# A change to a kernel

A Trainium2 kernel in raw Bass. Each change is traced through the code before it is run; then its result is given, and at the end why.

## The inputs

From the reference program:

~~~python
kernel_name = 'mk_adaln_ffn_d1_seqx_r4_8bed85'
~~~

The reference program's inputs, by name, type and shape:

~~~text
x: float32 [64, 64, 1024]
cond_128: float32 [64, 128]
fside_S_0: float32 [64]
L0_cond_weight: float32 [64, 16, 9]
L0_cond_c_weight: float32 [64, 128]
L0_ffn_gate: float32 [8, 16]
L0_ffn_kernel: float32 [1024, 1024]
L0_ffn_bias: float32 [1024]
L0_ffn_lora_A: float32 [16, 32, 1024]
L0_ffn_lora_B: float32 [16, 1024, 32]
L0_ffn_lora_A_shared: float32 [32, 1024]
L0_ffn_lora_B_shared: float32 [1024, 32]
~~~

## The kernel

This version passes the check below.

~~~python
import numpy as np
import concourse.bass as bass
from concourse import mybir
from contextlib import ExitStack
F32 = mybir.dt.float32
F32R = mybir.dt.float32r
ALU = mybir.AluOpType
ACT = mybir.ActivationFunctionType
AX = mybir.AxisListType
P = 128
NS, C, L = 64, 64, 1024
D = 1024
G, CG, TAPS = 4, 16, 9
CD = 128
NL, R = 16, 32
NB = 8
SB = NS // NB
J = 8
CH, CL = 4, 4
MB = L // J + 1
HALO = TAPS // 2
KC = 8
R8, RQ = 8, R // 8
STACK = 3 * R
ROWS = STACK + 2
PAD = J - 1
WIN = 2 * J
XM = [0, 17, 33, 49, 66, 82, 98, 114, MB]
XC = len(XM) - 1
XH = 4
XSPLIT = XM[XH]
SMALL = [0, NB, NB + G, NB + G + NS, NB + G + NS + C]
FIRST = ((0, 0), (1, 0), (0, 1), (1, 1))
ORDER = ((0, 0), (0, 1), (1, 0), (1, 1))
CT = 4
NP = MB // 2
FT = 6
SUM, EVEN, ODD = range(3)
def adaln_ffn(nc, x, x_rows, x_first, small, conv_w, kern, bias, lora_a, lora_b, shared, out):
    b_scratch = nc.dram_tensor("b_scratch", [2, NB, R, D], F32, kind="Internal").ap()
    x_t = x.rearrange("n (g co) l -> g n co l", g=G)
    out_t = out.rearrange("n (g co) l -> g n co l", g=G)
    la_v = lora_a.rearrange("n (r q) l -> (n r) q l", q=RQ)
    lb_v = lora_b.rearrange("n (o8 ol) r -> (n o8) (ol r)", o8=R8)
    bias_v = bias.rearrange("(o8 oh ol) -> oh o8 ol", o8=R8, oh=2)
    ctx = ExitStack()
    with ctx:
        def sb(name, shape, dt=F32):
            return ctx.enter_context(nc.sbuf_tensor(name, shape, dt))
        def ps(name, shape):
            return ctx.enter_context(nc.psum_tensor(name, shape, F32))
        def sem(name):
            return ctx.enter_context(nc.semaphore(name))
        def early(*specs):
            with ExitStack() as own:
                return [own.enter_context(nc.sbuf_tensor(*s)) for s in specs]
        w_hi = sb("w_hi", [P, KC, D], F32R)
        w_raw, = early(("w_raw", [P, KC, D], F32))
        w_lo = sb("w_lo", [P, KC, D], F32R)
        y_hi0, y_lo0 = sb("y_hi0", [P, 2, KC, P], F32R), sb("y_lo0", [P, 2, KC, P], F32R)
        z_all, as_st, bs_st = early(("z_all", [C, WIN, CG, J], F32), ("as_st", [P, KC, P], F32R), ("bs_st", [P, D], F32R))
        y_hi1, y_lo1 = sb("y_hi1", [P, 2, KC, P], F32R), sb("y_lo1", [P, 2, KC, P], F32R)
        sh_in, bias_nat, bias_hi, bias_lo = early(("sh_in", [P, D], F32), ("bias_nat", [16, 64], F32),
                                                 ("bias_hi", [16, 64], F32R), ("bias_lo", [16, 64], F32R))
        _, t01_raw = early(("res_front3", [P, 2, D], F32), ("t01_raw", [P, G, J, CG], F32))
        _, be_raw = early(("res_front", [P, 2, D], F32), ("be_raw", [P, RQ, 512], F32))
        _, be_lo = early(("res_front2", [P, 2, D], F32), ("be_lo", [P, RQ, 512], F32R))
        res = sb("res", [P, G, D])
        la, = early(("la", [P, RQ, L], F32))
        be_hi, = early(("be_hi", [P, RQ, 512], F32R))
        xd_hi, xd_lo = sb("xd_hi", [P, 2, NP, SB], F32R), sb("xd_lo", [P, 2, NP, SB], F32R)
        ax_st, ax_sum = sb("ax_st", [P, 2 * P], F32R), sb("ax_sum", [R, 2 * P])
        a_cur = sb("a_cur", [P, KC, 2, R], F32R)
        t01_hi = sb("t01_hi", [P, G, J, CG], F32R)
        t01_kept, = early(("t01_kept", [P, G, J, CG], F32))
        t01_lo = sb("t01_lo", [P, G, J, CG], F32R)
        lb, = early(("lb", [P, 2, 2048], F32))
        x_in = sb("x_in", [P, CL, L + 2 * HALO])
        x_tr = sb("x_tr", [P, MB + 1, SB, G])
        x_hi, x_lo = sb("x_hi", [P, 2, 2, NP + 1, SB], F32R), sb("x_lo", [P, 2, 2, NP + 1, SB], F32R)
        t_hi, t_lo = sb("t_hi", [P, G, WIN, CG], F32R), sb("t_lo", [P, G, WIN, CG], F32R)
        y_add, y_stage = sb("y_add", [P, 2, 512]), sb("y_stage", [P, 2, 512])
        w_pad, w_nat, cw_rep, sm, diag = early(
            ("w_pad", [C, CG, PAD + TAPS + PAD], F32), ("w_nat", [C, CG * TAPS], F32), ("cw_rep", [P, G, J, CG], F32),
            ("sm", [P, SMALL[-1]], F32), ("diag", [P, R8], F32))
        a_eff = sb("a_eff", [P, NB, KC, R])
        b_cur = sb("b_cur", [P, D], F32R)
        ctx_all = sb("ctx_all", [P, G, NS])
        ident, gmix = early(("ident", [P, P], F32), ("gmix", [P, NB, R8], F32))
        xd = sb("xd", [P, NP, SB])
        y_hi, y_lo = (y_hi0, y_hi1), (y_lo0, y_lo1)
        main = [ps(f"main{i}", [P, D]) for i in range(2)]
        conv = [ps(f"conv{i}", [P, 512]) for i in range(2)]
        spare = ps("spare", [P, 512])
        rank = ps("rank", [P, 512])
        ident_ready, halo_zero, pad_done = sem("ident_ready"), sem("halo_zero"), sem("pad_done")
        cw_in, small_in, shared_in = sem("cw_in"), sem("small_in"), sem("shared_in")
        bias_in, bias_put = sem("bias_in"), sem("bias_put")
        x_second_in = sem("x_second_in")
        x_first_in = [sem(f"x_first_in{i}") for i in range(2)]
        kern_in = [sem(f"kern_in{ma}") for ma in range(4)]
        la_in, lb_in = [sem(f"la_in{q}") for q in range(RQ)], sem("lb_in")
        z_done, t_tr, thi_done, tlo_done = sem("z_done"), sem("t_tr"), sem("thi_done"), sem("tlo_done")
        cwrep_done, ctx_mm, ctx_done = sem("cwrep_done"), sem("ctx_mm"), sem("ctx_done")
        diag_done, gmix_done, bs_hi, bs_lo = sem("diag_done"), sem("gmix_done"), sem("bs_hi"), sem("bs_lo")
        as_hi, as_lo = sem("as_hi"), sem("as_lo")
        bias_split, ones_put = sem("bias_split"), sem("ones_put")
        w_mm, w_sum, whi_done, wlo_done = sem("w_mm"), sem("w_sum"), sem("whi_done"), sem("wlo_done")
        a_mm, a_done, b_mm, b_turned = sem("a_mm"), sem("a_done"), sem("b_mm"), sem("b_turned")
        be_hid, be_lod, b_first = sem("be_hid"), sem("be_lod"), sem("b_first")
        be_out = [sem(f"be_out{i}") for i in range(2)]
        x0_hi, x0_lo, x0_pool, y0_lo = sem("x0_hi"), sem("x0_lo"), sem("x0_pool"), sem("y0_lo")
        t01_copied, t01_sum, t01_split = sem("t01_copied"), sem("t01_sum"), sem("t01_split")
        x_loaded, xt_done, xd_done, xhi_done, xlo_done = sem("x_loaded"), sem("xt_done"), sem("xd_done"), sem("xhi_done"), sem("xlo_done")
        conv_ready, conv_free = sem("conv_ready"), sem("conv_free")
        y_turned, yhi_done, ylo_done = sem("y_turned"), sem("yhi_done"), sem("ylo_done")
        ahi_done, acur_done, b_loaded = sem("ahi_done"), sem("acur_done"), sem("b_loaded")
        ax_ready, ax_half, ax_summed = sem("ax_ready"), sem("ax_half"), sem("ax_summed")
        axhi_done, axlo_done = sem("axhi_done"), sem("axlo_done")
        tile_done, main_free = sem("tile_done"), sem("main_free")
        res_in = [sem(f"res_in{g}") for g in range(G)]
        stored = [sem(f"stored{g}") for g in range(G)]
        block = ctx.enter_context(nc.Block())
        def y_part(y, h, t, mh):
            return y[h][:, t, 4 * mh:4 * mh + 4, :].rearrange("p k s -> p (k s)")
        def y_parity(y, h, t, e):
            return y[h][:, t].rearrange("p (i e l) s -> p e i (l s)", i=2, e=2)[:, e]
        def y_staged(e):
            return y_stage[:, e, :].rearrange("p (i f) -> p i f", i=2)
        def x_raw(g, i0=0, i1=NP + 1):
            return x_tr[:, 2 * i0:2 * i1, :, g].rearrange("p (i e) n -> p e i n", e=2)
        def x_block(e, i0, g):
            return x_tr[:, 2 * i0 + e:2 * i0 + e + 2 * NP - 1:2, :, g]
        def x_half(half):
            return ((0, XSPLIT // 2), (XSPLIT // 2, NP + 1))[half]
        def x_part(t, half):
            i0, i1 = x_half(half)
            return t[:, :, i0:i1, :]
        def a_row(b):
            return a_eff[:, bass.ds(b, 1), :, :].rearrange("p a k (q r) -> p (a k) q r", q=RQ)
        def a_part(i):
            return a_cur[:, :, i, :].rearrange("p k (r q) -> p k q r", q=RQ)
        def b_half(n):
            return b_cur[0:ROWS, :].rearrange("p (oh o8 ol) -> p o8 oh ol", oh=2, o8=R8)[:, 4 * n:4 * n + 4]
        def last_part(q):
            return (main[1][:, 512:768], main[0][:, 0:256])[q - 2]
        def small_part(i):
            return sm[:, SMALL[i]:SMALL[i + 1]]
        def w_bank(m):
            return (spare, rank)[m % 2][:, :]
        def f_bank(part):
            return (conv[0], conv[1], spare)[part][:, :]
        def a_out(q):
            return main[1][:, (q % 2) * 512:(q % 2 + 1) * 512].rearrange("p (b k m) -> p b k m", b=2, m=32)
        def load_first(eng, half):
            m0, m1 = ((0, XSPLIT), (XSPLIT, MB))[half]
            eng.dma_start(x_tr[:, m0:m1, :, :].rearrange("p m n g -> p (m n g)"),
                          x_first[0, :, m0 * SB * G:m1 * SB * G]).then_inc(x_first_in[half], 16)
        def load_la(eng, q):
            eng.dma_start(la[:, q, :], la_v[:, q, :]).then_inc(la_in[q], 16)
        def load_w(eng, ma):
            eng.dma_start(w_raw[:, 2 * ma:2 * ma + 2, :].rearrange("p j d -> p (j d)"), kern[ma]).then_inc(kern_in[ma], 16)
        @block.sync
        def _(sp):
            sp.dma_start(sm[:, :], small).then_inc(small_in, 16)
            load_la(sp, 0)
            load_first(sp, 0)
            load_la(sp, 1)
            sp.dma_start(sh_in[0:2 * R, :], shared).then_inc(shared_in, 16)
            for q in range(2, RQ):
                load_la(sp, q)
            load_w(sp, 0)
            load_w(sp, 1)
            load_first(sp, 1)
            for oh in range(2):
                sp.dma_start(bias_nat[oh * 8:(oh + 1) * 8, :], bias_v[oh]).then_inc(bias_in, 16)
            load_w(sp, 2)
            load_w(sp, 3)
            sp.dma_start(lb[:, :, :].rearrange("p h f -> p (h f)"), lb_v).then_inc(lb_in, 16)
            sp.wait_ge(bias_split, 2)
            for i, t in enumerate((bias_hi, bias_lo)):
                sp.dma_start(b_cur[STACK + i:STACK + i + 1, :].bitcast(F32), t[:, :].bitcast(F32)).then_inc(bias_put, 16)
            def load_res(b, g):
                sp.dma_start(res[:, g, :], x_t[g, bass.ds(b * SB, SB)]).then_inc(res_in[g], 16)
            def load_x(b):
                sp.dma_start(x_in[:, :, HALO:HALO + L], x_rows[bass.ds(b, 1)].rearrange("b p c l -> (b p) c l")).then_inc(x_loaded, 16)
            def load_b(b):
                for q, part in enumerate((0, 1, 0)):
                    sp.dma_start(b_cur[q * R:(q + 1) * R, :].bitcast(F32).rearrange("r (a d) -> r a d", a=1),
                                 b_scratch[part, bass.ds(b, 1), :, :].rearrange("a r d -> r a d")).then_inc(b_loaded, 16)
            def store(b, g):
                sp.wait_ge(main_free, b * G + (g + 1))
                put(b, g)
            def put(b, g):
                sp.dma_start(out_t[g, bass.ds(b * SB, SB)], res[:, g, :]).then_inc(stored[g], 16)
            sp.wait_ge(as_lo, 1)
            sp.wait_ge(bs_lo, 1)
            sp.wait_ge(as_hi, 2)
            sp.wait_ge(bs_hi, 2)
            load_res(0, 0)
            sp.wait_ge(bias_put, 32)
            load_res(0, 1)
            sp.wait_ge(xlo_done, 2)
            sp.dma_start(x_tr[:, 0:MB, :, :].rearrange("p m n g -> p (m n g)"), x_first[1]).then_inc(x_second_in, 16)
            sp.wait_ge(b_mm, RQ)
            sp.wait_ge(halo_zero, 3)
            sp.wait_ge(be_hid, 1)
            sp.wait_ge(be_lod, 1)
            for oh in range(2):
                for q, part in enumerate((be_hi, be_lo, be_hi)):
                    sp.dma_start(b_cur[q * R:(q + 1) * R, oh * 512:(oh + 1) * 512].bitcast(F32),
                                 part[oh * 64:oh * 64 + R, 0, :].bitcast(F32)).then_inc(b_first, 16)
            for i, (part, split) in enumerate(((be_hi, be_hid), (be_lo, be_lod))):
                sp.wait_ge(split, RQ)
                for oh in range(2):
                    for bq in range(2):
                        row = oh * 64 + bq * R
                        sp.dma_start(b_scratch[i, bq * 4:(bq + 1) * 4, :, oh * 512:(oh + 1) * 512].rearrange("b r d -> r b d"),
                                     part[row:row + R, :, :].bitcast(F32)).then_inc(be_out[i], 16)
            sp.wait_ge(b_first, 96)
            sp.wait_ge(be_out[0], 64)
            sp.wait_ge(be_out[1], 64)
            load_res(0, 2)
            load_res(0, 3)
            def turns(b, more_x=True, more_res=True):
                sp.wait_ge(main_free, b * G + 1)
                if not (isinstance(b, int) and b == 0):
                    sp.wait_ge(stored[3], b * 16)
                    load_res(b, 3)
                put(b, 0)
                if more_x:
                    if not (isinstance(b, int) and b == 0):
                        sp.wait_ge(xt_done, b * XC)
                    load_x(b + 2)
                store(b, 1)
                if more_res:
                    sp.wait_ge(stored[0], (b + 1) * 16)
                    load_res(b + 1, 0)
                store(b, 2)
                if more_res:
                    sp.wait_ge(stored[1], (b + 1) * 16)
                    load_res(b + 1, 1)
            def begin(b):
                sp.wait_ge(tile_done, b * G)
                load_b(b)
                store(b - 1, 3)
                sp.wait_ge(stored[2], b * 16)
                load_res(b, 2)
            turns(0)
            with sp.Fori(1, NB - 2) as b:
                begin(b)
                turns(b)
            begin(NB - 2)
            turns(NB - 2, more_x=False)
            begin(NB - 1)
            turns(NB - 1, more_x=False, more_res=False)
            for n, part in enumerate((slice(0, 512), slice(512, 768), slice(768, 1024))):
                sp.wait_ge(main_free, NB * G + n)
                sp.dma_start(out_t[G - 1, (NB - 1) * SB:NB * SB, :, part], res[:, G - 1, part]).then_inc(stored[G - 1], 16)
            for g in range(G):
                sp.wait_ge(stored[g], 16 * (NB + 2 * (g == G - 1)))
        @block.gpsimd
        def _(pool):
            nc.gpsimd.memset(ident[:, :], 0.0).then_inc(ident_ready, 1)
            pool.wait_ge(ident_ready, 1)
            nc.gpsimd.affine_select(out=ident[:, :], in_=ident[:, :], compare_op=ALU.not_equal, fill=1.0,
                                    base=0, pattern=[[-1, P]], channel_multiplier=1).then_inc(ident_ready, 1)
            def x_first_low(half):
                pool.wait_ge(x0_hi, 2 * half + 2)
                nc.gpsimd.tensor_tensor(x_part(x_lo[:, 1], half), x_raw(1, *x_half(half)),
                                        x_part(x_hi[:, 1], half).bitcast(F32), ALU.subtract).then_inc(x0_pool, 1)
            x_first_low(0)
            def x_low_second(t):
                pool.wait_ge(xhi_done, t + 1)
                nc.gpsimd.tensor_tensor(x_lo[:, t], x_raw(2 + t), x_hi[:, t].bitcast(F32),
                                        ALU.subtract).then_inc(xlo_done, 1)
            def x_low(u, h, t):
                pool.wait_ge(xhi_done, u * 4 + (2 * t - 5))
                nc.gpsimd.tensor_tensor(xd_lo[:, t], xd[:, :, :], xd_hi[:, t].bitcast(F32), ALU.subtract).then_inc(xlo_done, 1)
                pool.wait_ge(xhi_done, u * 4 + (2 * t - 4))
                nc.gpsimd.tensor_tensor(x_lo[:, t, :, 0:NP], x_raw(2 * h + t, 0, NP), x_hi[:, t, :, 0:NP].bitcast(F32),
                                        ALU.subtract).then_inc(xlo_done, 1)
            def y_low_first(i):
                t, mh = FIRST[i]
                pool.wait_ge(yhi_done, i + 1)
                nc.gpsimd.tensor_tensor(y_part(y_lo, 0, t, mh), y_stage[:, i % 2, :],
                                        y_part(y_hi, 0, t, mh).bitcast(F32), ALU.subtract).then_inc(y0_lo, 1)
            def y_low_second(i):
                t, mh = ORDER[i]
                pool.wait_ge(yhi_done, CT + i + 1)
                nc.gpsimd.tensor_tensor(y_part(y_lo, 1, t, mh), y_stage[:, i % 2, :],
                                        y_part(y_hi, 1, t, mh).bitcast(F32), ALU.subtract).then_inc(ylo_done, 1)
            def y_low(u, h, i):
                t, e = i // 2, i % 2
                pool.wait_ge(yhi_done, u * CT + (i + 1))
                nc.gpsimd.tensor_tensor(y_parity(y_lo, h, t, e), y_staged(e),
                                        y_parity(y_hi, h, t, e).bitcast(F32), ALU.subtract).then_inc(ylo_done, 1)
            def w_low(k):
                pool.wait_ge(whi_done, k + 1)
                nc.gpsimd.tensor_tensor(w_lo[:, k, :], w_raw[:, k, :], w_hi[:, k, :].bitcast(F32),
                                        ALU.subtract).then_inc(wlo_done, 1)
            def a_low(b):
                pool.wait_ge(ahi_done, b + 1)
                nc.gpsimd.tensor_tensor(a_part(1), a_row(b), a_part(0).bitcast(F32), ALU.subtract).then_inc(acur_done, 1)
            def be_low(b4):
                pool.wait_ge(be_hid, b4 + 1)
                nc.gpsimd.tensor_tensor(be_lo[:, b4, :], be_raw[:, b4, :], be_hi[:, b4, :].bitcast(F32),
                                        ALU.subtract).then_inc(be_lod, 1)
            y_low_first(0)
            y_low_first(1)
            w_low(0)
            w_low(1)
            w_low(2)
            pool.wait_ge(bias_split, 1)
            nc.gpsimd.tensor_tensor(bias_lo[:, :], bias_nat[:, :], bias_hi[:, :].bitcast(F32),
                                    ALU.subtract).then_inc(bias_split, 1)
            x_first_low(1)
            w_low(3)
            y_low_first(2)
            x_low_second(0)
            y_low_first(3)
            w_low(4)
            w_low(5)
            x_low_second(1)
            w_low(6)
            a_low(0)
            be_low(0)
            w_low(7)
            be_low(1)
            y_low_second(0)
            y_low_second(1)
            y_low_second(2)
            be_low(2)
            be_low(3)
            y_low_second(3)
            def unit(b, h, y=True, low=True):
                u = b * 2 + h
                for t in range(2):
                    if y:
                        y_low(u + 1, 1 - h, 2 * t)
                        y_low(u + 1, 1 - h, 2 * t + 1)
                    if low and h == 1 and t == 0:
                        a_low(b + 1)
                    if low:
                        x_low(u + 2, h, t)
            x_low(2, 0, 0)
            x_low(2, 0, 1)
            unit(0, 1)
            with pool.Fori(1, NB - 1) as b:
                unit(b, 0)
                unit(b, 1)
            unit(NB - 1, 0, low=False)
        @block.scalar
        def _(act):
            act.dma_start(w_nat[:, :], conv_w.rearrange("o c k -> o (c k)")).then_inc(cw_in, 16)
            def shared_high(q):
                row, at = ((0, R), (2 * R, 0))[q]
                nc.scalar.activation(as_st[row:row + R, :, :].rearrange("p k m -> p (k m)"), sh_in[0:R, :], ACT.Copy).then_inc(as_hi, 1)
                nc.scalar.activation(bs_st[at:at + R, :], sh_in[R:2 * R, :], ACT.Copy).then_inc(bs_hi, 1)
            for w in range(2):
                act.wait_ge(t_tr, w + 1)
                nc.scalar.activation(t_hi[:, :, w * J:(w + 1) * J, :].rearrange("p g s c -> p s g c"),
                                     main[0][:, w * 512:(w + 1) * 512].rearrange("p (s g c) -> p s g c", s=J, g=G),
                                     ACT.Copy).then_inc(thi_done, 1)
            def x_first_high(half):
                act.wait_ge(x_first_in[half], 16)
                if half:
                    act.wait_ge(halo_zero, 1)
                for t in range(2):
                    nc.scalar.activation(x_part(x_hi[:, t], half), x_raw(t, *x_half(half)), ACT.Copy).then_inc(x0_hi, 1)
            x_first_high(0)
            act.wait_ge(shared_in, 16)
            shared_high(0)
            shared_high(1)
            act.wait_ge(tlo_done, 2)
            nc.scalar.activation(t01_raw[:, :, :, :].rearrange("p g s c -> p s g c"),
                                 main[0][:, 512:1024].rearrange("p (s g c) -> p s g c", s=J, g=G), ACT.Copy).then_inc(t01_copied, 1)
            def y_high_first(u, i, order):
                t, mh = order[i]
                act.wait_ge(y_turned, u * CT + i + 1)
                nc.scalar.activation(y_part(y_hi, u, t, mh), y_stage[:, i % 2, :], ACT.Copy).then_inc(yhi_done, 1)
            def y_high(u, h, i):
                t, e = i // 2, i % 2
                act.wait_ge(y_turned, u * CT + (i + 1))
                nc.scalar.activation(y_parity(y_hi, h, t, e), y_staged(e), ACT.Copy).then_inc(yhi_done, 1)
            def x_high(u, h, t):
                if isinstance(u, int) and u == 2:
                    act.wait_ge(conv_ready, 2 * CT)
                    act.wait_ge(b_first, 96)
                    act.wait_ge(be_out[0], 64)
                    act.wait_ge(be_lod, RQ)
                else:
                    act.wait_ge(conv_ready, u * FT + (3 * t - 7))
                act.wait_ge(xd_done, u * 4 + (2 * t - 7))
                nc.scalar.activation(xd_hi[:, t], xd[:, :, :], ACT.Copy).then_inc(xhi_done, 1)
                act.wait_ge(xd_done, u * 4 + (2 * t - 6))
                nc.scalar.activation(x_hi[:, t, :, 0:NP], x_raw(2 * h + t, 0, NP), ACT.Copy).then_inc(xhi_done, 1)
            def w_high(k):
                act.wait_ge(w_sum, 2 * k + 2)
                nc.scalar.activation(w_hi[:, k, :], w_raw[:, k, :], ACT.Copy).then_inc(whi_done, 1)
            def a_high(b):
                nc.scalar.activation(a_part(0), a_row(b), ACT.Copy).then_inc(ahi_done, 1)
            def ax_high(u):
                act.wait_ge(ax_ready, u + 1)
                nc.scalar.activation(ax_sum[:, :], rank[R:2 * R, 0:2 * P], ACT.Copy).then_inc(ax_half, 1)
                act.wait_ge(ax_summed, u + 1)
                for q in range(2):
                    nc.scalar.activation(ax_st[q * R:(q + 1) * R, :], ax_sum[:, :], ACT.Copy).then_inc(axhi_done, 1)
            def x_high_second(t):
                act.wait_ge(conv_ready, t + 3)
                nc.scalar.activation(x_hi[:, t], x_raw(2 + t), ACT.Copy).then_inc(xhi_done, 1)
            y_high_first(0, 0, FIRST)
            y_high_first(0, 1, FIRST)
            w_high(0)
            w_high(1)
            w_high(2)
            x_first_high(1)
            act.wait_ge(bias_in, 32)
            nc.scalar.activation(bias_hi[:, :], bias_nat[:, :], ACT.Copy).then_inc(bias_split, 1)
            w_high(3)
            act.wait_ge(a_done, RQ)
            a_high(0)
            act.wait_ge(a_mm, RQ)
            act.wait_ge(t01_sum, 1)
            nc.scalar.activation(t01_hi[:, :, :, :], t01_raw[:, :, :, :], ACT.Copy).then_inc(t01_split, 1)
            nc.scalar.activation(t01_kept[:, :, :, :], t01_raw[:, :, :, :], ACT.Copy).then_inc(t01_split, 1)
            y_high_first(0, 2, FIRST)
            x_high_second(0)
            w_high(4)
            y_high_first(0, 3, FIRST)
            w_high(5)
            x_high_second(1)
            w_high(6)
            act.wait_ge(b_turned, RQ)
            for b4 in range(RQ):
                nc.scalar.activation(be_hi[:, b4, :], be_raw[:, b4, :], ACT.Copy).then_inc(be_hid, 1)
            w_high(7)
            act.wait_ge(w_mm, 2 * KC)
            y_high_first(1, 0, ORDER)
            y_high_first(1, 1, ORDER)
            ax_high(0)
            y_high_first(1, 2, ORDER)
            def unit(b, h, y=True, low=True, rank_first=True):
                u = b * 2 + h
                for t in range(2):
                    if y:
                        y_high(u + 1, 1 - h, 2 * t)
                        y_high(u + 1, 1 - h, 2 * t + 1)
                    if t == 0 and rank_first:
                        ax_high(u)
                        if low and h == 1:
                            a_high(b + 1)
                    if low:
                        x_high(u + 2, h, t)
            y_high_first(1, 3, ORDER)
            x_high(2, 0, 0)
            ax_high(1)
            a_high(1)
            x_high(2, 0, 1)
            unit(0, 1, rank_first=False)
            with act.Fori(1, NB - 1) as b:
                unit(b, 0)
                unit(b, 1)
            unit(NB - 1, 0, low=False)
            unit(NB - 1, 1, y=False, low=False)
        @block.vector
        def _(dve):
            nc.vector.memset(w_pad[:, :, 0:PAD], 0.0).then_inc(pad_done, 1)
            nc.vector.memset(w_pad[:, :, PAD + TAPS:], 0.0).then_inc(pad_done, 1)
            nc.vector.memset(x_tr[:, MB:, :, :], 0.0).then_inc(halo_zero, 1)
            dve.wait_ge(ident_ready, 2)
            nc.vector.tensor_reduce(diag[:, :], ident[:, :].rearrange("p (n r) -> p r n", r=R8), AX.X, ALU.add).then_inc(diag_done, 1)
            dve.wait_ge(small_in, 16)
            nc.vector.tensor_copy(cw_rep[:, :, :, :], small_part(3).rearrange("p (g c) -> p g c", g=G)
                                  .unsqueeze(2).broadcast_to([P, G, J, CG])).then_inc(cwrep_done, 1)
            dve.wait_ge(diag_done, 1)
            nc.vector.tensor_tensor(gmix[:, :, :], diag[:, :].unsqueeze(1).broadcast_to([P, NB, R8]),
                                    small_part(0).unsqueeze(2).broadcast_to([P, NB, R8]), ALU.mult).then_inc(gmix_done, 1)
            dve.wait_ge(cw_in, 16)
            nc.vector.tensor_copy(w_pad[:, :, PAD:PAD + TAPS], w_nat[:, :].rearrange("o (c k) -> o c k", k=TAPS)).then_inc(pad_done, 1)
            dve.wait_ge(pad_done, 3)
            wide = PAD + TAPS + PAD
            nc.vector.tensor_copy(z_all[:, :, :, :], bass.AP(w_pad[:, :, :].tensor, 0, [[CG * wide, C], [1, WIN], [wide, CG], [1, J]])
                                  ).then_inc(z_done, 1)
            def t_low(w):
                dve.wait_ge(thi_done, w + 1)
                part = t_hi[:, :, w * J:(w + 1) * J, :].rearrange("p g s c -> p s g c")
                nc.vector.tensor_tensor(t_lo[:, :, w * J:(w + 1) * J, :].rearrange("p g s c -> p s g c"),
                                        main[0][:, w * 512:(w + 1) * 512].rearrange("p (s g c) -> p s g c", s=J, g=G),
                                        part.bitcast(F32), ALU.subtract).then_inc(tlo_done, 1)
            def x_turn(b, c):
                m0, m1 = XM[c], XM[c + 1]
                blocks = x_in[:, :, :].rearrange("p c (m j) -> p m c j", j=J)[:, m0:m1]
                nc.vector.transpose(x_tr[:, m0:m1, :, :].rearrange("p m n g -> p m (n g)"), blocks).then_inc(xt_done, 1)
            def x_turns(b, c0, c1):
                if c0 == 0:
                    dve.wait_ge(x_loaded, b * 16 - 16)
                    dve.wait_ge(xlo_done, b * 8 - 6)
                for c in range(c0, c1):
                    x_turn(b, c)
            def y_tile(b, h, i, order=ORDER, first=False):
                u = b * 2 + h
                t, mh = order[i]
                dve.wait_ge(conv_ready, u * CT + (i + 1))
                if not (first and i < 2):
                    dve.wait_ge(y_turned, u * CT + (i - 1))
                term = ctx_all[:, 2 * h + t, bass.ds(b * SB, SB)].unsqueeze(1).broadcast_to([P, 64, SB])
                nc.vector.tensor_tensor(y_add[:, i % 2, :].rearrange("p (m n) -> p m n", n=SB),
                                        conv[i % 2][:, :].rearrange("p (m n) -> p m n", n=SB),
                                        term, ALU.add).then_inc(conv_free, 1)
                if first and i >= 2:
                    dve.wait_ge(y0_lo, i - 1)
                elif not first and isinstance(u, int) and u == 1 and i < 2:
                    dve.wait_ge(y0_lo, i + 3)
                elif not first:
                    dve.wait_ge(ylo_done, u * CT + (i - 1 - CT))
                dve.wait_ge(conv_free, u * CT + (i + 1))
                nc.vector.transpose(y_stage[:, i % 2, :].rearrange("p (a l n c) -> p a n l c", a=2, l=2, n=SB),
                                    y_add[:, i % 2, :].rearrange("p (a m n) -> p a n m", a=2, n=SB)).then_inc(y_turned, 1)
            def x_diff(u, b, h, t, between=None):
                g = 2 * h + t
                if isinstance(b, int) and b == 1:
                    dve.wait_ge(x_second_in, 16)
                else:
                    dve.wait_ge(xt_done, (b - 1) * XC)
                dve.wait_ge(xlo_done, u * 4 + (2 * t - 7))
                nc.vector.tensor_tensor(xd[:, :, :], x_block(0, 1, g), x_block(1, 0, g), ALU.subtract).then_inc(xd_done, 1)
                if between is not None:
                    ax_steps(between)
                dve.wait_ge(xd_done, u * 4 + (2 * t - 7))
                nc.vector.tensor_tensor(x_block(0, 0, g), x_block(0, 0, g), x_block(1, 0, g), ALU.subtract).then_inc(xd_done, 1)
            def y_pair(b, h, t):
                u = b * 2 + h
                at = 3 * t - 4
                term = ctx_all[:, 2 * h + t, bass.ds(b * SB, SB)].unsqueeze(1).broadcast_to([P, NP, SB])
                dve.wait_ge(conv_ready, u * FT + (at + 1))
                dve.wait_ge(y_turned, u * CT + 2 * t)
                nc.vector.tensor_tensor(y_add[:, 1, :].rearrange("p (m n) -> p m n", n=SB),
                                        f_bank(SUM).rearrange("p (m n) -> p m n", n=SB), term, ALU.add).then_inc(conv_free, 1)
                for e, part in enumerate((EVEN, ODD)):
                    dve.wait_ge(conv_ready, u * FT + (at + 2 + e))
                    dve.wait_ge(conv_free, u * FT + (at + 1 + e))
                    nc.vector.tensor_tensor(y_add[:, e, :], f_bank(part), y_add[:, 1, :], ALU.add).then_inc(conv_free, 1)
                for e in range(2):
                    dve.wait_ge(conv_free, u * FT + (at + 2 + e))
                    dve.wait_ge(ylo_done, u * CT + (2 * t + e - 5))
                    nc.vector.transpose(y_stage[:, e, :].rearrange("p (a l n c) -> p a n l c", a=2, l=2, n=SB),
                                        y_add[:, e, :].rearrange("p (a m n) -> p a n m", a=2, n=SB)).then_inc(y_turned, 1)
            def x_first_low(half):
                dve.wait_ge(x0_hi, 2 * half + 1)
                nc.vector.tensor_tensor(x_part(x_lo[:, 0], half), x_raw(0, *x_half(half)),
                                        x_part(x_hi[:, 0], half).bitcast(F32), ALU.subtract).then_inc(x0_lo, 1)
            def w_add(m):
                k, half = m // 2, slice((m % 2) * 512, (m % 2 + 1) * 512)
                dve.wait_ge(kern_in[k // 2], 16)
                dve.wait_ge(w_mm, m + 1)
                nc.vector.tensor_tensor(w_raw[:, k, half], w_bank(m), w_raw[:, k, half], ALU.add).then_inc(w_sum, 1)
            def a_turn(q):
                dve.wait_ge(a_mm, q + 1)
                nc.vector.transpose(a_eff[:, :, :, q * R8:(q + 1) * R8].rearrange("p (h b) k r -> p h k b r", h=2),
                                    a_out(q)).then_inc(a_done, 1)
            def b_turn(s):
                dve.wait_ge(b_mm, s + 1)
                nc.vector.transpose(
                    be_raw[:, :, :].rearrange("p b (o i) -> p i b o", o=R8)[:, s * 16:(s + 1) * 16],
                    conv[s % 2][:, :].rearrange("p (i r) -> p i r", r=R)).then_inc(b_turned, 1)
            dve.wait_ge(ctx_mm, 1)
            nc.vector.tensor_tensor(ctx_all[:, :, :], rank[:, 256:512].rearrange("p (g n) -> p g n", g=G),
                                    small_part(1).unsqueeze(2).broadcast_to([P, G, NS]), ALU.add).then_inc(ctx_done, 1)
            t_low(0)
            t_low(1)
            x_first_low(0)
            a_turn(0)
            dve.wait_ge(ctx_done, 1)
            y_tile(0, 0, 0, FIRST, first=True)
            dve.wait_ge(as_hi, 1)
            nc.vector.tensor_tensor(as_st[R:2 * R, :, :].rearrange("p k m -> p (k m)"), sh_in[0:R, :],
                                    as_st[0:R, :, :].rearrange("p k m -> p (k m)").bitcast(F32), ALU.subtract).then_inc(as_lo, 1)
            dve.wait_ge(bs_hi, 1)
            nc.vector.tensor_tensor(bs_st[2 * R:STACK, :], sh_in[R:2 * R, :], bs_st[R:2 * R, :].bitcast(F32),
                                    ALU.subtract).then_inc(bs_lo, 1)
            dve.wait_ge(t01_copied, 1)
            nc.vector.tensor_tensor(t01_raw[:, :, :, :].rearrange("p g s c -> p s g c"),
                                    main[0][:, 0:512].rearrange("p (s g c) -> p s g c", s=J, g=G),
                                    t01_raw[:, :, :, :].rearrange("p g s c -> p s g c"), ALU.add).then_inc(t01_sum, 1)
            a_turn(1)
            y_tile(0, 0, 1, FIRST, first=True)
            w_add(0)
            w_add(1)
            a_turn(2)
            w_add(2)
            w_add(3)
            a_turn(3)
            for m in range(4, 8):
                w_add(m)
            x_first_low(1)
            y_tile(0, 0, 2, FIRST, first=True)
            w_add(8)
            w_add(9)
            y_tile(0, 0, 3, FIRST, first=True)
            w_add(10)
            w_add(11)
            dve.wait_ge(t01_split, 2)
            b_turn(0)
            b_turn(1)
            w_add(12)
            w_add(13)
            b_turn(2)
            b_turn(3)
            w_add(14)
            w_add(15)
            nc.vector.memset(x_in[:, :, 0:HALO], 0.0).then_inc(halo_zero, 1)
            nc.vector.memset(x_in[:, :, HALO + L:], 0.0).then_inc(halo_zero, 1)
            nc.vector.memset(ax_st[STACK:ROWS, :].bitcast(F32), 1.0).then_inc(ones_put, 1)
            y_tile(0, 1, 0)
            y_tile(0, 1, 1)
            def ax_steps(u):
                dve.wait_ge(ax_half, u + 1)
                nc.vector.tensor_tensor(ax_sum[:, :], rank[0:R, 0:2 * P], ax_sum[:, :], ALU.add).then_inc(ax_summed, 1)
                dve.wait_ge(axhi_done, u * 2 + 2)
                nc.vector.tensor_tensor(ax_st[2 * R:STACK, :], ax_sum[:, :],
                                        ax_st[0:R, :].bitcast(F32), ALU.subtract).then_inc(axlo_done, 1)
            def finish(b, g):
                dve.wait_ge(tile_done, b * G + (g + 1))
                dve.wait_ge(res_in[g], b * 16 + 16)
                nc.vector.tensor_tensor(res[:, g, :], main[g % 2][:, :], res[:, g, :], ALU.add).then_inc(main_free, 1)
            def unit(b, h, y=True, turn=True, begun=False):
                u = b * 2 + h
                nb, nh = (b, 1) if h == 0 else (b + 1, 0)
                if y:
                    y_pair(nb, nh, 0)
                if begun:
                    finish(b, 2 * h)
                if not begun:
                    ax_steps(u)
                if turn and h == 0:
                    x_turns(b + 1, 0, XC)
                if not begun:
                    finish(b, 2 * h)
                if turn:
                    x_diff(u + 2, b + 1, h, 0)
                if y:
                    y_pair(nb, nh, 1)
                if turn:
                    x_diff(u + 2, b + 1, h, 1)
                if y:
                    finish(b, 2 * h + 1)
            ax_steps(0)
            y_tile(0, 1, 2)
            finish(0, 0)
            y_tile(0, 1, 3)
            finish(0, 1)
            dve.wait_ge(t01_split, 2)
            nc.vector.tensor_tensor(t01_lo[:, :, :, :], t01_kept[:, :, :, :], t01_hi[:, :, :, :].bitcast(F32),
                                    ALU.subtract).then_inc(t01_split, 1)
            x_diff(2, 1, 0, 0)
            x_diff(2, 1, 0, 1, between=1)
            unit(0, 1, begun=True)
            with dve.Fori(1, NB - 1) as b:
                unit(b, 0)
                unit(b, 1)
            unit(NB - 1, 0, turn=False)
            unit(NB - 1, 1, y=False, turn=False)
            dve.wait_ge(res_in[G - 1], NB * 16)
            dve.wait_ge(tile_done, NB * G)
            nc.vector.tensor_tensor(res[:, G - 1, 0:512], main[1][:, 0:512], res[:, G - 1, 0:512],
                                    ALU.add).then_inc(main_free, 1)
            for q in (2, 3):
                part = slice(q * 256, (q + 1) * 256)
                dve.wait_ge(tile_done, NB * G + (q - 1))
                nc.vector.tensor_tensor(res[:, G - 1, part], last_part(q), res[:, G - 1, part], ALU.add).then_inc(main_free, 1)
        @block.tensor
        def _(pe):
            mm = nc.tensor.matmul
            pe.wait_ge(ident_ready, 2)
            for _ in range(2):
                mm(main[1][:, 0:256], ident[:, :], ident[:, :].unsqueeze(1).broadcast_to([P, 2, P]), start=True, stop=True)
            pe.wait_ge(small_in, 16)
            pe.wait_ge(cwrep_done, 1)
            for g in range(G):
                last = mm(rank[:, 256 + g * NS:256 + (g + 1) * NS], cw_rep[:, g, :, :].rearrange("p j c -> p (j c)"),
                          small_part(2), start=True, stop=True)
            last.then_inc(ctx_mm, 1)
            pe.wait_ge(z_done, 1)
            for w in range(2):
                for s in range(J):
                    last = nc.tensor.transpose(main[0][:, (w * J + s) * C:(w * J + s + 1) * C],
                                               z_all[:, WIN - 1 - (w * J + s), :, :].rearrange("o c j -> o (c j)"),
                                               ident[0:C, 0:C])
                last.then_inc(t_tr, 1)
            def convolve(b, h, i, order=ORDER, first=False):
                u = b * 2 + h
                t, mh = order[i]
                if first:
                    pe.wait_ge(x0_hi, 2 * mh + (t + 1))
                else:
                    pe.wait_ge(xlo_done, t + 1)
                if not (first and i < 2):
                    pe.wait_ge(conv_free, u * CT + (i - 1))
                n = 0
                for lhs, rhs in ((t_hi, x_hi), (t_lo, x_hi), (t_hi, x_lo)):
                    if first and rhs is x_lo:
                        pe.wait_ge((x0_lo, x0_pool)[t], mh + 1)
                    if first and lhs is t_lo:
                        pe.wait_ge(tlo_done, 2)
                    for w in range(2):
                        at = J - J * w
                        for e in range(2):
                            i0 = mh * 32 + (e + w) // 2
                            last = mm(conv[i % 2][:, e * 256:(e + 1) * 256],
                                      lhs[:, 2 * h + t, at:at + J, :].rearrange("p s c -> p (s c)"),
                                      rhs[:, t, (e + w) % 2, i0:i0 + 32, :].rearrange("p m n -> p (m n)"),
                                      start=n == 0, stop=n == 11)
                            n += 1
                last.then_inc(conv_ready, 1)
            def fast(b, h, t):
                u = b * 2 + h
                g = 2 * h + t
                taps = [(tt[:, g, at:at + J, :].rearrange("p s c -> p (s c)"), tl[:, g, at:at + J, :].rearrange("p s c -> p (s c)"))
                        for tt, tl, at in ((t01_hi, t01_lo, 0), (t_hi, t_lo, J), (t_hi, t_lo, 0))]
                blocks = [tuple(v.rearrange("p m n -> p (m n)") for v in pair)
                          for pair in ((x_hi[:, t, 1, 0:NP, :], x_lo[:, t, 1, 0:NP, :]),
                                       (x_hi[:, t, 0, 0:NP, :], x_lo[:, t, 0, 0:NP, :]), (xd_hi[:, t], xd_lo[:, t]))]
                pe.wait_ge(xlo_done, u * 4 + (2 * t - 4))
                if isinstance(u, int) and u == 2 and t == 0:
                    pe.wait_ge(conv_free, 2 * CT)
                    pe.wait_ge(t01_split, 3)
                for part in (SUM, EVEN, ODD):
                    if not (isinstance(u, int) and u == 2 and t == 0):
                        pe.wait_ge(conv_free, u * FT + (3 * t - 6 + part))
                    (t_h, t_l), (x_h, x_l) = taps[part], blocks[part]
                    mm(f_bank(part), t_h, x_h, start=True, stop=False)
                    mm(f_bank(part), t_h, x_l, start=False, stop=False)
                    mm(f_bank(part), t_l, x_h, start=False, stop=True).then_inc(conv_ready, 1)
            def merge(m):
                if m < 2:
                    pe.wait_ge(as_hi, 2)
                    pe.wait_ge(bs_hi, 2)
                    pe.wait_ge(as_lo, 1)
                    pe.wait_ge(bs_lo, 1)
                    pe.wait_ge(ctx_done, 1)
                else:
                    pe.wait_ge(w_sum, m - 1)
                mm(w_bank(m), as_st[0:STACK, m // 2, :], bs_st[0:STACK, (m % 2) * 512:(m % 2 + 1) * 512],
                   start=True, stop=True).then_inc(w_mm, 1)
            def mix_a(q):
                pe.wait_ge(la_in[q], 16)
                if q < 2:
                    pe.wait_ge(gmix_done, 1)
                else:
                    pe.wait_ge(a_done, q - 1)
                for bh in range(2):
                    for i in range(2):
                        for jh in range(4):
                            last = mm(a_out(q)[jh * 32:(jh + 1) * 32, bh, 4 * i:4 * i + 4].rearrange("p k m -> p (k m)"),
                                      gmix[:, bh * 4:bh * 4 + 4, :].rearrange("p b r -> p (b r)"),
                                      la[:, q, :].rearrange("p (i m e h l) -> p i e l m h", i=2, m=32, e=2, h=4)[:, i, :, :, :, jh],
                                      start=True, stop=True)
                last.then_inc(a_mm, 1)
            def mix_b(s):
                if s < 2:
                    pe.wait_ge(conv_free, CT)
                    pe.wait_ge(lb_in, 16)
                else:
                    pe.wait_ge(b_turned, s - 1)
                for oh in range(2):
                    last = mm(conv[s % 2][oh * 64:(oh + 1) * 64, :], gmix[:, :, :].rearrange("p b r -> p (b r)"),
                              lb[:, oh, s * 512:(s + 1) * 512], start=True, stop=True)
                last.then_inc(b_mm, 1)
            def quarter(q, k):
                yh, yl = y_hi[1][:, 1, k, :], y_lo[1][:, 1, k, :]
                for lhs, rhs, first in ((yh, w_hi, True), (yh, w_lo, False), (yl, w_hi, False)):
                    mm(last_part(q), lhs, rhs[:, k, q * 256:(q + 1) * 256], start=k == 0 and first, stop=False)
            def quarter_rank(q):
                mm(last_part(q), ax_st[0:ROWS, P:2 * P],
                   b_cur[0:ROWS, :].rearrange("p (oh o8 ol) -> p o8 oh ol", oh=2, o8=R8)[:, 2 * q:2 * q + 2],
                   start=False, stop=True).then_inc(tile_done, 1)
            def dense(h, t, k, halves=(0, 1), products=(0, 1, 2)):
                yh, yl = y_hi[h][:, t, k, :], y_lo[h][:, t, k, :]
                for i in products:
                    lhs, rhs, first = ((yh, w_hi, True), (yh, w_lo, False), (yl, w_hi, False))[i]
                    for n in halves:
                        mm(main[t][:, n * 512:(n + 1) * 512], lhs, rhs[:, k, n * 512:(n + 1) * 512],
                           start=k == 0 and first, stop=False)
            def lowrank(t, halves=(0, 1)):
                for n in halves:
                    last = mm(main[t][:, n * 512:(n + 1) * 512], ax_st[0:ROWS, t * P:(t + 1) * P],
                              b_half(n), start=False, stop=True)
                last.then_inc(tile_done, 1)
            def with_a(h):
                for k in range(KC):
                    lhs = a_cur[:, k, :, :].rearrange("p a r -> p (a r)")
                    for y in (y_hi, y_lo):
                        last = mm(rank[0:2 * R, 0:2 * P], lhs, y[h][:, :, k, :],
                                  start=k == 0 and y is y_hi, stop=k == KC - 1 and y is y_lo)
                last.then_inc(ax_ready, 1)
            mix_a(0)
            pe.wait_ge(thi_done, 2)
            convolve(0, 0, 0, FIRST, first=True)
            convolve(0, 0, 1, FIRST, first=True)
            mix_a(1)
            mix_a(2)
            merge(0)
            merge(1)
            mix_a(3)
            merge(2)
            merge(3)
            def chunk(k):
                pe.wait_ge(yhi_done, 2 if k < 4 else 4)
                pe.wait_ge(whi_done, k + 1)
                for product, low in ((0, None), (2, y0_lo), (1, wlo_done)):
                    for t in range(2):
                        if k == 0 and t == 1 and product == 0:
                            pe.wait_ge(a_done, RQ)
                        if low is y0_lo:
                            pe.wait_ge(y0_lo, (0 if k < 4 else 2) + t + 1)
                        elif low is wlo_done:
                            pe.wait_ge(wlo_done, k + 1)
                        dense(0, t, k, products=(product,))
            pe.wait_ge(t01_sum, 1)
            chunk(0)
            merge(4)
            merge(5)
            merge(6)
            merge(7)
            chunk(1)
            convolve(0, 0, 2, FIRST, first=True)
            merge(8)
            merge(9)
            chunk(2)
            convolve(0, 0, 3, FIRST, first=True)
            merge(10)
            merge(11)
            chunk(3)
            mix_b(0)
            mix_b(1)
            merge(12)
            merge(13)
            chunk(4)
            mix_b(2)
            mix_b(3)
            merge(14)
            merge(15)
            chunk(5)
            pe.wait_ge(b_turned, RQ)
            convolve(0, 1, 0)
            convolve(0, 1, 1)
            chunk(6)
            pe.wait_ge(acur_done, 1)
            pe.wait_ge(w_sum, 2 * KC)
            with_a(0)
            convolve(0, 1, 2)
            convolve(0, 1, 3)
            pe.wait_ge(wlo_done, KC)
            dense(0, 0, KC - 1)
            pe.wait_ge(axlo_done, 1)
            pe.wait_ge(ones_put, 1)
            pe.wait_ge(bias_put, 32)
            pe.wait_ge(b_first, 96)
            lowrank(0)
            dense(0, 1, KC - 1)
            lowrank(1)
            def unit(b, h, y=True, final=False, late=False):
                u = b * 2 + h
                nb, nh = (b, 1) if h == 0 else (b + 1, 0)
                pe.wait_ge(ylo_done, u * CT - 2)
                pe.wait_ge(main_free, u * 2 - 1)
                for k in range(4):
                    dense(h, 0, k)
                if y and not late:
                    fast(nb, nh, 0)
                for k in range(4, KC):
                    dense(h, 0, k)
                pe.wait_ge(ylo_done, u * CT)
                pe.wait_ge(acur_done, b + 1)
                pe.wait_ge(ax_summed, u)
                with_a(h)
                pe.wait_ge(main_free, u * 2)
                def first_rank():
                    pe.wait_ge(axlo_done, u + 1)
                    if not (isinstance(b, int) and b == 0):
                        pe.wait_ge(b_loaded, b * 48)
                    lowrank(0)
                if final:
                    for k in range(KC):
                        dense(h, 1, k, (0,))
                        if k == 4:
                            first_rank()
                    lowrank(1, (0,))
                    for k in range(KC):
                        quarter(2, k)
                    quarter_rank(2)
                    pe.wait_ge(main_free, NB * G - 1)
                    for k in range(KC):
                        quarter(3, k)
                    quarter_rank(3)
                    return
                for k in range(3):
                    dense(h, 1, k)
                if not late:
                    first_rank()
                if y:
                    fast(nb, nh, 0 if late else 1)
                if late:
                    first_rank()
                for k in range(3, 6):
                    dense(h, 1, k)
                if y and late:
                    fast(nb, nh, 1)
                for k in range(6, KC):
                    dense(h, 1, k)
                lowrank(1)
            unit(0, 1, late=True)
            with pe.Fori(1, NB - 1) as b:
                unit(b, 0)
                unit(b, 1)
            unit(NB - 1, 0)
            unit(NB - 1, 1, y=False, final=True)
_INS = ['x', 'x_rows', 'x_first', 'small', 'L0_cond_weight', 'L0_ffn_kernel', 'L0_ffn_bias', 'L0_ffn_lora_A', 'L0_ffn_lora_B',
        'shared']
def _laid_out(inputs, name):
    if name == 'x_rows':
        return inputs['x'].reshape(NB, SB * G, CH, CL, L).transpose(0, 2, 1, 3, 4).reshape(NB, P, CL, L)
    if name == 'x_first':
        padded = np.pad(inputs['x'][:2 * SB], ((0, 0), (0, 0), (HALO, HALO))).reshape(2, SB, G, CH, CL, MB, J)
        return padded.transpose(0, 3, 4, 6, 5, 1, 2).reshape(2, P, MB * SB * G)
    if name == 'small':
        return np.concatenate([np.repeat(inputs['L0_ffn_gate'].T, R8, axis=0), np.tile(inputs['fside_S_0'].reshape(G, CG).T, (J, 1)),
                               inputs['cond_128'].T, inputs['L0_cond_c_weight'].T], axis=1)
    if name == 'shared':
        rows = inputs['L0_ffn_lora_A_shared'].reshape(R, 2, 32, 2, 4, 2).transpose(0, 1, 3, 5, 4, 2).reshape(R, L)
        return np.concatenate([rows, inputs['L0_ffn_lora_B_shared'].T], axis=0)
    if name == 'L0_ffn_kernel':
        return inputs[name].reshape(2, 32, 2, 4, 2, D).transpose(0, 2, 3, 1, 4, 5).reshape(4, P, 2 * D)
    return inputs[name]
def kernel(**inputs):
    import concourse.bacc as bacc
    from concourse.bass_utils import run_bass_kernel_spmd
    nc = bacc.Bacc("TRN2", target_bir_lowering=False, num_devices=1)
    arrays, args = {}, []
    inputs = {name: np.asarray(a) for name, a in inputs.items()}
    for name in _INS:
        a = np.ascontiguousarray(_laid_out(inputs, name))
        arrays[f"in_{name}"] = a
        args.append(nc.dram_tensor(f"in_{name}", a.shape, mybir.dt.from_np(a.dtype), kind="ExternalInput").ap())
    args.append(nc.dram_tensor("out", (NS, C, L), F32, kind="ExternalOutput").ap())
    adaln_ffn(nc, *args)
    r = run_bass_kernel_spmd(nc, [arrays], core_ids=[0])
    return r.results[0]["out"]
~~~

## The check

Each version is built for the chip and then run in the instruction-level simulator with its race detector on. The run must end, and the outputs must be finite and agree with the reference within bounds. A version can fail by a data race, a semaphore race, a deadlock, NaN or inf, wrong values, a read of memory that it has not written, or a refusal by the build. The simulator fills memory that was never written with NaN and refuses most reads of bytes that still belong to an earlier tile.

## Change 1, to the kernel above

~~~diff
--- before.py
+++ after.py
@@ -270,6 +270,15 @@
                 nc.gpsimd.tensor_tensor(x_part(x_lo[:, 1], half), x_raw(1, *x_half(half)),
                                         x_part(x_hi[:, 1], half).bitcast(F32), ALU.subtract).then_inc(x0_pool, 1)
             x_first_low(0)
+            pool.wait_ge(x0_pool, 1)
+            pool.wait_ge(as_hi, 1)
+            nc.gpsimd.tensor_tensor(as_st[R:2 * R, :, :].rearrange("p k m -> p (k m)"), sh_in[0:R, :],
+                                    as_st[0:R, :, :].rearrange("p k m -> p (k m)").bitcast(F32), ALU.subtract).then_inc(as_lo, 1)
+            pool.wait_ge(as_lo, 1)
+            pool.wait_ge(bs_hi, 1)
+            nc.gpsimd.tensor_tensor(bs_st[2 * R:STACK, :], sh_in[R:2 * R, :], bs_st[R:2 * R, :].bitcast(F32),
+                                    ALU.subtract).then_inc(bs_lo, 1)
+            pool.wait_ge(bs_lo, 1)
             def x_low_second(t):
                 pool.wait_ge(xhi_done, t + 1)
                 nc.gpsimd.tensor_tensor(x_lo[:, t], x_raw(2 + t), x_hi[:, t].bitcast(F32),
@@ -573,12 +582,6 @@
             a_turn(0)
             dve.wait_ge(ctx_done, 1)
             y_tile(0, 0, 0, FIRST, first=True)
-            dve.wait_ge(as_hi, 1)
-            nc.vector.tensor_tensor(as_st[R:2 * R, :, :].rearrange("p k m -> p (k m)"), sh_in[0:R, :],
-                                    as_st[0:R, :, :].rearrange("p k m -> p (k m)").bitcast(F32), ALU.subtract).then_inc(as_lo, 1)
-            dve.wait_ge(bs_hi, 1)
-            nc.vector.tensor_tensor(bs_st[2 * R:STACK, :], sh_in[R:2 * R, :], bs_st[R:2 * R, :].bitcast(F32),
-                                    ALU.subtract).then_inc(bs_lo, 1)
             dve.wait_ge(t01_copied, 1)
             nc.vector.tensor_tensor(t01_raw[:, :, :, :].rearrange("p g s c -> p s g c"),
                                     main[0][:, 0:512].rearrange("p (s g c) -> p s g c", s=J, g=G),
@@ -821,9 +824,9 @@
             chunk(0)
             merge(4)
             merge(5)
+            chunk(1)
             merge(6)
             merge(7)
-            chunk(1)
             convolve(0, 0, 2, FIRST, first=True)
             merge(8)
             merge(9)
~~~

### Trace

1. The hunks.
   - Pool hunk: after `x_first_low(0)` it adds waits on `x0_pool`, `as_hi`, `as_lo`, `bs_hi` and `bs_lo`. It also adds two subtractions that write `as_st[32:64]` and `bs_st[64:96]` from `sh_in`.
   - Vector hunk: removes the same two subtractions with their waits `as_hi` 1 and `bs_hi` 1.
   - Tensor hunk: `chunk(1)` moves from after `merge(7)` to before `merge(6)`. Banks: `main[0]`, `main[1]`, `spare`, `rank`.

2. Who writes the new Pool operands? `shared_high(0)` uses `row, at = 0, 32`. It writes `as_st[0:32]` from `sh_in[0:32]`, then `bs_st[32:64]` from `sh_in[32:64]`, taking `as_hi` and `bs_hi` to 1. Pool reads exactly those rows after waits of 1. The call with q=1 writes `as_st[64:96]` and `bs_st[0:32]`, disjoint from Pool's outputs. `sh_in` arrived before ACT's copies through `act.wait_ge(shared_in, 16)`, and Pool inherits that order through `as_hi`.

3. Are the operands legal on Pool? All are SBUF. Inputs start at partition 0 with output at 32, then at 32 with output at 64. The two inputs of each instruction share a start and a shape: 32 rows, 1024 elements. F32R output with a bitcast F32 input already appears in `x_low`. The Trainium skill says each core works on its own 16 partitions and gives no express rule for a shifted output. It does describe a Pool instruction reading rows that another core wrote. Starts are on quadrant boundaries, so some refusal risk remains, but no printed rule is broken.

4. Do Pool cores run into each other? Consecutive Pool instructions are not a barrier. Here `x0_pool` 1 is awaited before the first subtraction, `as_lo` 1 before the second, and `bs_lo` 1 before `y_low_first(0)`. Each semaphore still has one incrementing engine: `as_lo` and `bs_lo` get one increment each, and the next `x0_pool` increment comes later on the same queue.

5. Who consumes the results? `merge(0)` and `merge(1)` wait `as_lo` 1, `bs_lo` 1, `as_hi` 2 and `bs_hi` 2. Later merges follow on PE. Reads of `as_st[0:96]` are covered.

6. Aliases of `as_st`/`bs_st`: `z_all` takes 16·16·8·4 = 8192 bytes, then 4096 for each of the two, 16384 in all, over `y_hi1` (8192) and `y_lo1` (8192). ACT writes `y_hi1` after `w_mm` 16. `y_low_second` writes `y_lo1` after the matching `yhi_done`. The merges precede these, and they had waited for Pool.

7. Aliases of `sh_in`: its bytes 0..4095 lie in `res[:,0]`. `load_res(0, 0)` follows SP waits on `as_hi` 2 and `bs_hi` 2, and on `as_lo` and `bs_lo`, which now mean Pool completion. `t01_raw` and `be_raw` begin at byte 8192 and miss it.

8. Did DVE lean on the removed waits? The next DVE step waits `t01_copied`, which ACT increments after both `shared_high` calls. It touches `main[0]` and `t01_raw` only. `a_turn(1)` waits `a_mm` 2, and `y_tile` waits `conv_ready` 2. No later DVE access touches `sh_in`, `as_st` or `bs_st`. DVE's later use of `res` passes through `res_in`.

9. Can the added Pool waits close a cycle? ACT reaches `shared_high` after `t_tr`, `x_first_in[0]` and `shared_in`, none needing Pool work after `x_first_low(0)`. PE's `convolve(0,0,1)` needs `x0_pool` 1, issued before the new block. `merge(0)` waits for Pool, while Pool needs only ACT's copies. DVE reaches `y_tile(0,0,1)` without a merge, so `y_low_first(1)` can proceed.

10. Can `chunk(1)` run before `merge(6)`? It needs `whi_done` 2, `yhi_done` 2, `y0_lo` 2 and `wlo_done` 2. `w_high(1)` needs `w_sum` 4, from `w_add(0..3)` and merges 0..3. DVE's intervening `a_turn(2)` needs `mix_a(2)`, already issued before the merges. `w_low(1)` then supplies `wlo_done` 2. Nothing here needs `w_mm` 7. `w_high(2)` needs `w_sum` 6, supplied by merges 4 and 5, and comes after `w_high(1)` on ACT anyway. Once `chunk(1)` ends, merges 6 and 7 wait `w_sum` 5 and 6, already reachable, and DVE's `w_add(6)` resumes.

11. Is PSUM safe after the swap? `chunk(1)` has `start=False` throughout and adds in `main[0]` and `main[1]`. The merges write `spare` and `rank`, so no zero region of `main` is cleared. `a_done` 4 and `t01_sum` 1 were awaited by or before `chunk(0)`, so both `main` tensors are free of DVE readers. The order of k in the sums is unchanged, as is the `w_mm` numbering: merge m still yields m+1. `w_lo[:,1]` overlays `w_raw[:,1]`, but its Pool write is awaited through `wlo_done` 2.

12. Later trips: the Fori bodies use none of the moved semaphores. Block 1, a middle block and block 7 retain their counts. `x_first_low(1)` still raises `x0_pool` to 2 for `convolve(0,0,2)` and `(0,0,3)`.

13. Forecast: a pass. The riskiest new access is Pool's read of `sh_in` against `load_res(0, 0)`, closed by `sp.wait_ge(as_lo, 1)` and `sp.wait_ge(bs_lo, 1)`. The residue is the shifted-partition Pool output of step 3.

Verdict before the run: it passes the check (chance of passing: 87 in 100).

### Result

The version passed the check. It also gave the right result on a Trainium2 chip.

## Why change 1 passed

A near version failed with a data race:

~~~text
RaceCondition: Serialization hazard (Pool instruction with Q7 core 2 writing SBUF partitions 32-47 then Pool instruction with Q7 core 0 writing SBUF partitions 32-47): the earlier instruction is Pool instruction #8 and engine Pool is only synchronized with Pool instructions through #7 when the current instruction issues; two Q7 cores both reading, or both writing, the same 16 SBUF partitions at the same time can corrupt data and hang the Pool engine (seen on trn2 hardware). Make the Pool engine wait for the earlier instruction's completion before it issues the current one.
Earlier instruction:
[cut]
~~~

From that version to this one:

~~~diff
--- before.py
+++ after.py
@@ -271,10 +271,13 @@
                                         x_part(x_hi[:, 1], half).bitcast(F32), ALU.subtract).then_inc(x0_pool, 1)
             x_first_low(0)
+            pool.wait_ge(x0_pool, 1)
             pool.wait_ge(as_hi, 1)
             nc.gpsimd.tensor_tensor(as_st[R:2 * R, :, :].rearrange("p k m -> p (k m)"), sh_in[0:R, :],
                                     as_st[0:R, :, :].rearrange("p k m -> p (k m)").bitcast(F32), ALU.subtract).then_inc(as_lo, 1)
+            pool.wait_ge(as_lo, 1)
             pool.wait_ge(bs_hi, 1)
             nc.gpsimd.tensor_tensor(bs_st[2 * R:STACK, :], sh_in[R:2 * R, :], bs_st[R:2 * R, :].bitcast(F32),
                                     ALU.subtract).then_inc(bs_lo, 1)
+            pool.wait_ge(bs_lo, 1)
             def x_low_second(t):
                 pool.wait_ge(xhi_done, t + 1)
@@ -822,7 +825,7 @@
             merge(4)
             merge(5)
+            chunk(1)
             merge(6)
             merge(7)
-            chunk(1)
             convolve(0, 0, 2, FIRST, first=True)
             merge(8)
~~~

The two subtractions moved to Pool are the weak place, because their outputs do not start at partition 0. In a Pool compute instruction the Q7 cores are counted from the operand's start partition, as the message shows by naming core 0 as a writer of partitions 32-47. `x_first_low(0)` spans all 128 partitions, so core 2 writes 32-47. The first new subtraction writes `as_st[R:2 * R, ...]`, partitions 32 to 63, so core 0 writes 32-47. Without a completion wait, two cores may write the same 16 partitions at the same time, although the tensors are different.

The near version lacked `pool.wait_ge(x0_pool, 1)`, and its message describes this pattern: core 2, then core 0, on 32-47. The pair is likely `x_first_low(0)` and the `as_st` subtraction, since the instruction text is cut. In this version that wait separates them. `pool.wait_ge(as_lo, 1)` separates the `as_st` write from the `bs_st` one, which reads from 32 and writes from 64. `pool.wait_ge(bs_lo, 1)` separates that from `y_low_first(0)`, again on 128 partitions. Removal of either of these two alone was not run.

The data is ordered too: `as_hi` and `bs_hi` at 1 cover the copied rows, and the merges and `load_res(0, 0)` wait on `as_lo` and `bs_lo`.

The trace in hindsight. Step 4 decided it: it names the three completion waits and that consecutive Pool instructions are no barrier. It did not state the start-relative core count or the clash on partitions 32-47.

Step 8 holds for the tensors by name: DVE names none of `sh_in`, `as_st` and `bs_st` again. By bytes, `sh_in` lies in `res[:,0]`, which `finish` accesses, and the step covers that with `res_in`. `y_lo1` overlays the other two, and DVE does not access it.

Step 12 is false where it names `convolve(0,0,2)`: `FIRST[2]` is `(0, 1)`, so `t` is 0 and that call waits on `x0_lo`. Only `convolve(0,0,3)` waits for `x0_pool` 2.

Step 13 is false at "The riskiest new access is Pool's read of `sh_in`": the near version's failure is between Pool instructions, closed by Pool's own waits.

The run settles step 3's doubt about the shifted output: it was built and gave the right result on the chip.

To carry over. When an instruction with operands that start at a partition other than 0 is moved to Pool, count its Q7 cores from each operand's start and check for a completion wait before it and after it against neighbours whose different cores reach the same 16 partitions, even in unrelated tensors.
